# A change to a kernel

A Trainium2 kernel in raw Bass. Each change is traced through the code before it is run; then its result is given, and at the end why.

## The inputs

The reference program's inputs, by name, type and shape:

~~~text
x: float32 [4, 512, 128]
ctx_1024: float32 [4, 77, 128]
L0_ffn_gate_w: float32 [128, 8]
L0_ffn_bias: float32 [8]
L0_ffn_up_w: float32 [8, 128, 512]
L0_ffn_up_b: float32 [8, 512]
L0_ffn_down_w: float32 [8, 512, 128]
L0_ffn_down_b: float32 [8, 128]
L0_ffn_sw_up: float32 [128, 512]
L0_ffn_sb_up: float32 [512]
L0_ffn_sw_down: float32 [512, 128]
L0_ffn_sb_down: float32 [128]
~~~

## The kernel

This version passes the check below. Parts that the changes do not touch are left out, as marked.

~~~python
from contextlib import ExitStack
import concourse.bass as bass
from concourse import mybir
F32 = mybir.dt.float32
F16 = mybir.dt.float16
BF16 = mybir.dt.bfloat16
U32 = mybir.dt.uint32
ALU = mybir.AluOpType
ACT = mybir.ActivationFunctionType
AX_X = mybir.AxisListType.X
P = 128
B, S, H = 4, 512, 128
SMALL = 77
TILES = B * S // P
TPB = S // P
BLOCKS = 16
W = S // BLOCKS
STEPS = SMALL + BLOCKS - 1
# ... lines 19 to 22 left out
PER = 3
QS = -(-(SMALL + 1) // PER)
ABOVE = PER * QS - SMALL
GROUP = 32
# ... lines 27 to 37 left out
E, TOP = 8, 2
I = 4 * H
NCH = I // P
SLOTS = 2
Y_SLOTS = 4
HALVES = 2
ET = 2 * P
PARTS = ET // P
TILES_EACH = B * S // ET
CAPACITY = B * S + ET
PAD_ROW = E * CAPACITY
POOL_PATH = B - 1
# ... lines 50 to 55 stand in the diff
    with ExitStack() as stack:
        def sb(name, shape, dt=F32):
            return stack.enter_context(nc.sbuf_tensor(name, shape, dt))
        def sem(name):
            return stack.enter_context(nc.semaphore(name))
        banks = [stack.enter_context(nc.psum_tensor(f"bank{i}", [P, 512], F32)) for i in range(8)]
        arena_a = sb("arena_a", [P, STEPS * (W + 1)])
        arena_b = sb("arena_b", [P, max((STEPS + 1) * (W + 1), (B - 1) * NCH * S // 2)])
        arena_c = sb("arena_c", [P, STEPS * (W + 1)])
# ... lines 65 to 68 left out
        best = arena_c[0:LANES, :].rearrange("l (s w) -> l s w", w=W + 1)
# ... lines 70 to 79 left out
        x_sb = sb("x_sb", [P, TILES, H])
        ctx_sb = sb("ctx_sb", [SMALL, B, H])
        ident = sb("ident", [P, P])
        ones = sb("ones", [P, SMALL])
# ... lines 84 to 87 left out
        stats = sb("stats", [P, TILES, 6])
        mv = sb("mv", [P, TILES, 2])
        sd = sb("sd", [P, TILES])
        rstd = sb("rstd", [P, TILES])
        shift = sb("shift", [P, TILES])
        row_and_place = sb("row_and_place", [P, TILES, H + 2])
        y = row_and_place[:, :, 0:H]
        row_hi = row_and_place[:, :, 0:H // 2].bitcast(F16)
        row_lo = row_and_place[:, :, H // 2:H].bitcast(F16)
# ... lines 97 to 100 left out
        ctxsq = sb("ctxsq", [SMALL, H])
# ... lines 102 to 105 left out
        x2 = sb("x2", [P, TILES, H])
        padding = sb("padding", [P, PARTS, H + 2])
        def piece(n):
            return arena_d[:, n * I:(n + 1) * I] if n < D_PIECES else arena_g[:, (n - D_PIECES) * I:(n - D_PIECES + 1) * I]
        exits = arena_b[:, 0:PER * S].bitcast(F16).rearrange("p (k s) -> p k s", k=PER)
        def halves(arena, first, n=1):
            return arena[:, first * S // 2:(first + n) * S // 2].bitcast(F16)
        targets = [halves(arena_b, 2 * PER + k) for k in range(PER)]
        stays = [halves(arena_c, k) for k in range(PER)]
        lowered = [halves(arena_c, PER + k) for k in range(PER)]
        below = halves(arena_c, 2 * PER)
# ... lines 117 to 126 left out
        ctx_terms = sb("ctx_terms", [SMALL, TERMS, B, H], BF16)
        minus_small = sb("minus_small", [SMALL, SMALL], BF16)
        up_hi = sb("up_hi", [P, (E + 1) * I], F16)
        up_lo = sb("up_lo", [P, (E + 1) * I], F16)
        down_hi = sb("down_hi", [P, (E + 1) * I], F16)
        down_lo = sb("down_lo", [P, (E + 1) * I], F16)
# ... lines 133 to 137 left out
        up_bias = sb("up_bias", [P, E + 1, NCH])
        tile_bias = sb("tile_bias", [P, EXPERT_TILES, NCH])
        shared_b = sb("shared_b", [P, 1])
        gatesT = sb("gatesT", [P, TILES * E])
        same_token = sb("same_token", [P, TILES, E])
        logits = sb("logits", [P, TILES, E])
        score = sb("score", [P, TILES, E])
        score2 = sb("score2", [P, TILES, E])
        top = sb("top", [P, TOP, TILES])
        is_top = sb("is_top", [P, TILES, E])
        met = sb("met", [P, TILES, E])
        pick = sb("pick", [P, TOP, TILES, E])
        picked = sb("picked", [P, TILES, E], F16)
        denom = sb("denom", [P, TILES])
        part = sb("part", [P, TOP, TILES, E])
        gates = sb("gates", [P, TILES, E])
        not_earlier = sb("not_earlier", [P, P], F16)
        ones16 = sb("ones16", [P, P], F16)
        carry_on = [sb(f"carry_on{i}", [P, E, t1 - t0]) for i, (t0, t1) in enumerate(ROUTED)]
        first_row = sb("first_row", [P, len(ROUTED) + 1, E])
        thresholds = sb("thresholds", [P, E, TILES_EACH])
        tile_no = sb("tile_no", [P, EXPERT_TILES])
# ... lines 160 to 184 stand in the diff
                n *= m
            n = n // 2 if dt == F16 else n
            view = arena[:, start:start + n]
            view = view.bitcast(F16) if dt == F16 else view
            names = " ".join("abc"[:len(shape)])
            sizes = dict(zip("abc", shape))
            return view.rearrange(f"p ({names}) -> p {names}", **sizes), start + n
        x_flat = x_sb[:].rearrange("p n d -> p (n d)")
        result, at = within(x_flat, 0, (B, TPB, H))
        hid, at = within(arena_f, 0, (SLOTS, HALVES, I * PARTS // HALVES))
        hid_hi, at = within(arena_d, TILES * H, (SLOTS, HALVES, I * PARTS // HALVES), F16)
        shared_hi = [within(arena_b, b * NCH * S // 2, (NCH, S), F16)[0] for b in range(B - 1)]
        shared_hi.append(within(arena_f, 2 * B * S, (NCH, S), F16)[0])
        y_row, at = within(arena_d, at, (Y_SLOTS, PARTS, H))
        S_LAST = at
        xT, at = within(arena_a, TILES * P, (SLOTS, HALVES * ET), F16)
        x_row, at = within(arena_f, B * S, (ROW_HOMES, PARTS * (H + 2)))
        x_row = x_row.rearrange("p k (n d) -> p k n d", n=PARTS)
        hid_lo, at = within(arena_g, 0, (SLOTS, HALVES, I * PARTS // HALVES), F16)
# ... lines 204 to 209 left out
        row_and_place2, at = within(arena_c, 0, (TILES, H + 2))
        weight = row_and_place[:, :, H + 1], row_and_place2[:, :, H + 1]
        peak = sb("peak", [P, B, TPB])
        peak_eps = sb("peak_eps", [P, B, TPB])
        inv_peak = sb("inv_peak", [P, B, TPB])
        dist_dram = nc.dram_tensor("dist_dram", (DRAM_ROWS, PITCH), F32, kind="Internal")
        choice_dram = nc.dram_tensor("choice_dram", (DRAM_ROWS, CHOICE_PITCH), F16, kind="Internal")
        sorted_dram = nc.dram_tensor("sorted_dram", (PAD_ROW + ET, H + 2), F32, kind="Internal")
        expert_dram = nc.dram_tensor("expert_dram", (TOP * B * S, H), F32, kind="Internal")
# ... lines 219 to 226 left out
        pool_step = sem("pool_step")
# ... lines 228 to 293 left out
        route = sem("route")
# ... lines 295 to 297 left out
        gates_ready = sem("gates_ready")
        gatesT_in_psum = sem("gatesT_in_psum")
        gatesT_ready = sem("gatesT_ready")
        bias_cleared = sem("bias_cleared")
        bias_in = sem("bias_in")
        slots_ready = sem("slots_ready")
# ... lines 304 to 310 stand in the diff
        second_places = sem("second_places")
        second_in = [sem(f"second_in{b}") for b in range(B)]
        pool_held = sem("pool_held")
        path_by_pool = sem("path_by_pool")
        x_row_in = [sem(f"x_row_in{k}") for k in range(ROW_HOMES)]
        xT_in_psum = sem("xT_in_psum")
# ... lines 317 to 352 left out
        def batch_tiles(b):
            return slice(b * TPB, (b + 1) * TPB)
        def group_list(g):
            return list(range(g * TPB, (g + 1) * TPB))
        def skewed(dram, s0, s1):
            return bass.AP(tensor=dram, offset=(PAD + s0 - (BLOCKS - 1)) * PITCH + B * S - W,
                           ap=[[PITCH - W, LANES], [PITCH, s1 - s0], [1, W]])
        def matrix_rows(dram, r0, r1, b0=0, b1=B, c0=0, c1=S):
            return bass.AP(tensor=dram, offset=(PAD + r0 + BLOCKS * b0) * PITCH + (B - 1 - b0) * S + c0,
# ... lines 362 to 364 left out
        def skewed_choice(s0, s1):
            return bass.AP(tensor=choice_dram, offset=(PAD + s0 - (BLOCKS - 1)) * CHOICE_PITCH + CHOICE_PITCH - 2 * W,
                           ap=[[CHOICE_PITCH - 2 * W, LANES], [CHOICE_PITCH, s1 - s0], [1, 2 * W]])
        def choice_rows(b, q0, q1):
            return bass.AP(tensor=choice_dram,
                           offset=(PAD + PER * q0 - ABOVE + BLOCKS * b) * CHOICE_PITCH + (B - 1 - b) * 2 * S,
                           ap=[[PER * CHOICE_PITCH, q1 - q0], [CHOICE_PITCH, PER], [1, 2 * S]])
        above_first = bass.AP(tensor=choice_dram, offset=(PAD - ABOVE) * CHOICE_PITCH + (B - 1) * 2 * S,
# ... lines 373 to 378 left out
        def read_results(engine, k):
            for b in range(B):
                first = k * B * S + b * S
# ... lines 382 to 388 left out
        def summed(n):
            return banks[n // TPB][:, n % TPB * H:(n % TPB + 1) * H]
        def walk(engine, b, meet):
            at, kept, word = [slice(0, 1)], 0, slice(0, 1)
            for n in range(1, QS):
                q = QS - n
                bits = engine.value_load(exits[b * GROUP + q:b * GROUP + q + 1, 0, word].bitcast(mybir.dt.uint16))
                column = bits & (2 * S - 2)
                word = bass.ds(column, 1)
                at.append(bass.ds(column, 1))
# ... lines 399 to 409 left out
        def _(sp):
# ... lines 411 to 413 left out
            for r0 in (-PAD, SMALL):
                sp.dma_start(matrix_rows(dist_dram, r0, r0 + PAD), big[:].unsqueeze(1).to_broadcast([PAD, B, S])
# ... lines 416 to 421 left out
            for k, (s0, s1) in enumerate(zip(DIST_BOUNDS, DIST_BOUNDS[1:])):
# ... lines 423 to 429 left out
            for e in range(E + 1):
                sp.dma_start(piece(2 * e), up_w[e] if e < E else sw_up).then_inc(stage_ld[e], 16)
                sp.dma_start(piece(2 * e + 1).rearrange("p (c d) -> p c d", d=H),
# ... lines 433 to 446 left out
            sp.wait_ge(choice_out[1], 16)
            read_rows(sp, 1, range(B))
            ship(2)
            ship(3)
            for k in (2, 3):
# ... lines 452 to 458 stand in the diff
                rows = sorted_dram.ap()[first, :].rearrange("(p n) d -> p n d", n=PARTS)
                sp.dma_start(rows, padding[:]).then_inc(pads_out, 16)
            sp.wait_ge(ffn_const_ready, 1)
            pad(slice(PAD_ROW, PAD_ROW + ET))
            for b in range(B):
                if b:
                    sp.wait_ge(row_lo_ready, b)
                else:
                    sp.wait_ge(row_lo_by_pool, 1)
                sp.dma_start(row_and_place2[:, batch_tiles(b), 0:H], row_and_place[:, batch_tiles(b), 0:H]
                             ).then_inc(second_in[b], 16)
            sp.wait_ge(ends_ready, 1)
# ... lines 471 to 479 stand in the diff
                load(j, j % ROW_HOMES)
                if j == ROW_HOMES:
                    sp.wait_ge(bias_cleared, 1)
                if j >= ROW_HOMES and j < ROW_HOMES + TILES:
                    t = j - ROW_HOMES
                    sp.dma_start(bias_of_tile[t * E:(t + 1) * E, t * H:(t + 1) * H], down_b).then_inc(bias_in, 16)
            for k in range(Y_SLOTS):
                sp.wait_ge(y_row_out[k], 16 * PARTS * len(range(k, EXPERT_TILES, Y_SLOTS)))
# ... lines 488 to 493 left out
        def _(pool):
            pool.memset(ident[:], 0.0).then_inc(pool_step, 1)
            pool.memset(ones[:], 1.0)
            pool.memset(eps[:], EPS)
            pool.wait_ge(pool_step, 1)
            pool.affine_select(out=ident[:], in_=ident[:], compare_op=ALU.not_equal, fill=1.0, base=0,
                               pattern=[[-1, P]], channel_multiplier=1).then_inc(const_ready, 1)
# ... lines 501 to 503 left out
            pool.memset(ends[:], 0.0).then_inc(pool_step, 1)
            pool.wait_ge(pool_step, 2)
            pool.affine_select(out=ends[:], in_=ends[:], compare_op=ALU.not_equal, fill=1.0, base=1 - BLOCKS,
                               pattern=[[-BLOCKS, B]], channel_multiplier=1).then_inc(pads_ready, 1)
# ... lines 508 to 510 left out
            pool.memset(of_batch[:, B - 1:B], -1.0).then_inc(pool_step, 1)
            pool.iota(columns[:], pattern=[[2, S]], base=1 - LOW, channel_multiplier=0,
                      allow_small_or_imprecise_dtypes=True)
            pool.wait_ge(pool_step, 3)
            pool.affine_select(out=own_q[:], in_=own_q[:], compare_op=ALU.not_equal, fill=1.0, base=0,
                               pattern=[[-GROUP, B], [-1, QS]], channel_multiplier=1)
            pool.affine_select(out=own_row[:], in_=own_row[:], compare_op=ALU.not_equal, fill=1.0, base=2,
                               pattern=[[-PER * GROUP, B], [-1, SMALL + 6]], channel_multiplier=PER)
            pool.affine_select(out=of_batch[:], in_=of_batch[:], compare_op=ALU.is_ge, fill=0.0, base=0,
                               pattern=[[-GROUP, B]], channel_multiplier=1).then_inc(pool_step, 1)
            pool.wait_ge(pool_step, 4)
            pool.affine_select(out=of_batch[:], in_=of_batch[:], compare_op=ALU.is_ge, fill=0.0, base=GROUP - 1,
                               pattern=[[GROUP, B]], channel_multiplier=-1)
            pool.tensor_tensor(own_q[:, 0:2], own_q[:, 0:2], own_q[:, 2:4], ALU.add)
            pool.tensor_tensor(own_row[:, 0:2], own_row[:, 0:2], own_row[:, 2:4], ALU.add).then_inc(pool_step, 1)
            pool.wait_ge(pool_step, 5)
            pool.tensor_tensor(own_q[:, 0], own_q[:, 0], own_q[:, 1], ALU.add)
            pool.tensor_tensor(own_row[:, 0], own_row[:, 0], own_row[:, 1], ALU.add).then_inc(walk_const_ready, 1)
# ... lines 529 to 533 left out
            pool.memset(ones16[:], 1.0)
            for kept in carry_on:
                pool.memset(kept[:], 1.0)
            pool.iota(thresholds[:], pattern=[[CAPACITY, E], [ET, TILES_EACH]], base=0, channel_multiplier=0,
                      allow_small_or_imprecise_dtypes=True)
            pool.iota(first_row[:, 0], pattern=[[CAPACITY, E]], base=0, channel_multiplier=0,
# ... lines 540 to 547 stand in the diff
            pool.memset(same_token[:, :, 0], 0.0)
            pool.iota(padding[:, :, H].bitcast(U32), pattern=[[0, PARTS]], base=TOP * B * S, channel_multiplier=0)
            pool.affine_select(out=ident16[:], in_=ident16[:], compare_op=ALU.not_equal, fill=1.0, base=0,
                               pattern=[[-1, P]], channel_multiplier=1)
            pool.affine_select(out=not_earlier[:], in_=not_earlier[:], compare_op=ALU.is_ge, fill=-1.0, base=-1,
                               pattern=[[1, P]], channel_multiplier=-1).then_inc(ffn_const_ready, 1)
            pool.affine_select(out=scale_up[:], in_=scale_up[:], compare_op=ALU.not_equal, fill=WSCALE, base=0,
                               pattern=[[-1, P]], channel_multiplier=1)
            pool.affine_select(out=minus_one[:], in_=minus_one[:], compare_op=ALU.not_equal, fill=-1.0, base=0,
                               pattern=[[-1, P]], channel_multiplier=1).then_inc(split_const_ready, 1)
            pool.wait_ge(small_hi, 1)
            pool.tensor_tensor(gate_lo[:], gate_ld[:], gate_hi[:], ALU.subtract).then_inc(weights_ready, 1)
# ... lines 560 to 562 left out
            def meet(q, column):
                group = slice(GROUP, 2 * GROUP)
                return pool.tensor_copy(met_at[group, q, :].unsqueeze(2), exits[group, :, column])
# ... lines 566 to 572 left out
            pool.tensor_tensor(held[:, POOL_PATH], held[:, POOL_PATH], columns[0:SMALL], ALU.subtract).then_inc(pool_held, 1)
            pool.wait_ge(pool_held, 2)
            pool.tensor_scalar(on_path[:, POOL_PATH], held[:, POOL_PATH], 0.0, None, ALU.is_equal).then_inc(path_by_pool, 1)
            pool.iota(row_and_place2[:, :, H].bitcast(U32), pattern=[[P, TILES]], base=B * S, channel_multiplier=1
                      ).then_inc(second_places, 1)
            pool.wait_ge(row_hi_ready, 1)
            pool.tensor_tensor(row_lo[:, batch_tiles(0)], y2[:, batch_tiles(0), :], row_hi[:, batch_tiles(0)], ALU.subtract
# ... lines 580 to 597 stand in the diff
                    place_of = x_row[:, j % ROW_HOMES, n, H:H + 1].bitcast(U32)
                    pool.indirect_dma_start(
                        out=expert_dram.ap(), in_=y_row[:, j % Y_SLOTS, n, :], in_offset=None,
                        out_offset=bass.IndirectOffsetOnAxis(ap=place_of, axis=0),
                        bounds_check=TOP * B * S - 1, oob_is_err=False
                    ).then_inc(y_row_out[j % Y_SLOTS], 16)
        @block.scalar
        def _(act):
# ... lines 606 to 629 left out
            act.activation(up_bias[:].rearrange("p e c -> p (e c)"), banks[0][:, 0:(E + 1) * NCH], ACT.Copy
# ... lines 631 to 633 left out
            for n in range(2 * (E + 1) + 1):
                if n < 2 * (E + 1):
                    hi = up_hi if n % 2 == 0 else down_hi
                    act.wait_ge(stage_ld[n // 2], 32)
                    act.activation(hi[:, n // 2 * I:(n // 2 + 1) * I], piece(n), ACT.Copy, scale=WSCALE
                                   ).then_inc(halves_hi, 1)
                if n:
                    lo = up_lo if n % 2 == 1 else down_lo
                    act.wait_ge(rest_in_psum, n)
                    act.activation(lo[:, (n - 1) // 2 * I:((n - 1) // 2 + 1) * I], banks[SPLIT_BANKS[(n - 1) % 2]][:],
# ... lines 644 to 653 left out
            def keep(to, row, a, scale, done):
                act.activation(to.rearrange("p (k c) -> p k c", c=W), row_choice[:, row, :, a, :], ACT.Copy, scale=scale
                               ).then_inc(done, 1)
# ... lines 657 to 661 left out
            def meet(q, column):
                group = slice(0, GROUP)
                return act.activation(met_at[group, q, :].unsqueeze(2), exits[group, :, column], ACT.Copy)
# ... lines 665 to 682 left out
            def high_rows(g):
                act.wait_ge(y2_ready, TPB * (g + 1))
# ... lines 685 to 709 left out
            def shared():
# ... lines 711 to 714 left out
                for n in range(B * NCH):
# ... lines 716 to 719 left out
                    act.activation(shared_g[:, n % 2, :], banks[S_UP_BANKS[n % 2]][:], ACT.Gelu,
                                   bias=up_bias[:, E, n % NCH:n % NCH + 1], scale=1.0 / WSCALE).then_inc(s_gelu_done, 1)
# ... lines 722 to 724 left out
                    if n == NCH - 1:
                        act.wait_ge(gatesT_in_psum, 1)
                        act.activation(gatesT[:], banks[GATES_BANK][:, 0:TILES * E], ACT.Copy).then_inc(gatesT_ready, 1)
# ... lines 728 to 761 left out
            for k in range(Y_SLOTS):
                act.wait_ge(y_row_out[k], 16 * PARTS * len(range(k, EXPERT_TILES, Y_SLOTS)))
# ... lines 764 to 770 left out
        def _(pe):
# ... lines 772 to 776 left out
            for b in range(B + 1):
                if b < B:
                    for n in range(TPB):
                        pe.wait_ge(y_ready, b * TPB + n + 1)
# ... lines 781 to 825 left out
            for end in range(2):
                o = banks[BOUNDS_BANK][0:SMALL, end * B:(end + 1) * B]
                for k in range(PER):
                    first = 2 + end + ABOVE - k
# ... lines 830 to 847 left out
            def ask_gate(g):
                pe.wait_ge(y2T_lo_ready, g + 1)
                for n, t in enumerate(group_list(g)):
                    cols = slice(t * P, (t + 1) * P)
# ... lines 852 to 856 left out
            def count_rows(i):
                t0, t1 = ROUTED[i]
                n = E * (t1 - t0)
                pe.wait_ge(picked_ready, i + 1)
                chosen = picked[:, t0:t1].rearrange("p n e -> p e n")
# ... lines 862 to 881 left out
            def shared_up(b, c):
# ... lines 883 to 887 left out
                w = slice(E * I + c * P, E * I + (c + 1) * P)
                t = slice(b * S, (b + 1) * S)
                three_passes(banks[S_UP_BANKS[n % 2]][:], up_hi[:, w], up_lo[:, w], yT_hi[:, t], yT_lo[:, t],
                             True, True).then_inc(s_up_done, 1)
            def shared_down(b):
# ... lines 893 to 897 left out
                for c in range(NCH):
                    w = slice(E * I + c * P, E * I + (c + 1) * P)
# ... lines 900 to 902 left out
            def shared():
                for b in range(B + 2):
                    if b < B:
                        for c in range(NCH):
                            shared_up(b, c)
                            if b == 0 and c == 1:
                                count_rows(1)
                    if b == 0:
                        pe.wait_ge(gates_ready, 1)
                        pe.transpose(banks[GATES_BANK][:, 0:TILES * E], gates[:].rearrange("p n e -> p (n e)"), ident[:]
# ... lines 913 to 919 stand in the diff
                for half in range(HALVES):
                    for n in range(PARTS):
                        mm = pe.matmul(banks[XT_BANKS[k]][:, half * ET + n * P:half * ET + (n + 1) * P],
                                       x_row[:, home, n, half * H // 2:(half + 1) * H // 2].bitcast(F16), ident16[:],
# ... lines 924 to 945 stand in the diff
                                          down_hi[:, w], down_lo[:, w], c == 0, c == NCH - 1)
                mm.then_inc(y_done, 1)
            shared()
            pe.wait_ge(accT_ready, B)
            for j in range(SLOTS):
                turn(j, j)
            for j in range(EXPERT_TILES + SLOTS):
                if j >= SLOTS:
                    down(j - SLOTS, j % SLOTS)
                if j < EXPERT_TILES:
                    up(j, j % SLOTS)
                if j + SLOTS < EXPERT_TILES:
                    turn(j + SLOTS, j % SLOTS)
            pe.wait_ge(gelu_done, EXPERT_TILES * HALVES)
            pe.wait_ge(gatesT_ready, 1)
            pe.wait_ge(bias_in, 16 * TILES)
# ... lines 962 to 965 left out
            for b in range(B):
                pe.wait_ge(by_token_in[b], 16 * TOP)
                for k in range(TOP):
                    mm = pe.matmul(banks[b][:], ident[:], by_token[k][:, b * S:(b + 1) * S], start=False,
                                   stop=k == TOP - 1)
                mm.then_inc(total_in_psum, 1)
        @block.vector
        def _(dve):
            def norm_stats(src, tiles, done, stats_sem, var_sem):
                for n in tiles:
                    ins = dve.bn_stats(stats[:, n, :], src(n))
                ins.then_inc(stats_sem, 1)
                dve.wait_ge(stats_sem, done + 1)
                for n in tiles:
                    ins = dve.bn_aggr(mv[:, n, :], stats[:, n, :])
                ins.then_inc(var_sem, 1)
            def norm_apply(src, b, sd_sem, rstd_sem, y_sem):
# ... lines 983 to 986 left out
                for n in range(b * TPB, (b + 1) * TPB):
                    ins = dve.tensor_scalar(y[:, n, :], src[:, n, :], mv[:, n, 0:1], rstd[:, n:n + 1],
                                            ALU.subtract, ALU.mult)
                    if y_sem is y_ready:
                        ins.then_inc(y_sem, 1)
                if y_sem is not y_ready:
                    ins.then_inc(y_sem, 1)
            for b in range(B + 1):
                if b < B:
                    dve.wait_ge(x_in[b], 16)
                    norm_stats(lambda n: x_sb[:, n, :], range(b * TPB, (b + 1) * TPB), b, stats_ready, var_ready)
# ... lines 998 to 1000 left out
            for b in range(B):
                dve.wait_ge(d2_in_psum, b + 1)
                dve.tensor_scalar(dist[:, b, :], banks[4 + b][0:SMALL, :], aa[:, b:b + 1], 0.0, ALU.add, ALU.max
                                  ).then_inc(d2_ready, 1)
            dve.wait_ge(pads_ready, 1)
            dve.tensor_reduce(end_lane[:], ends[:], AX_X, ALU.max).then_inc(lanes_ready, 1)
            dve.wait_ge(lanes_ready, 1)
            dve.tensor_scalar(dsk[:, :, 0], best[:, :, 0], end_lane[:, 0:1], None, ALU.mult).then_inc(lanes_ready, 1)
            dve.tensor_scalar(cost[:, 0, 0:1], end_lane[:, 0:1], -BIG, BIG, ALU.mult, ALU.add
# ... lines 1010 to 1012 left out
            for s in range(STEPS):
# ... lines 1014 to 1024 left out
                dve.tensor_tensor_scan(cost[:, s + 1, :], best[:, s, :], dsk[:, s, :], edge[:, s % 2:s % 2 + 1],
                                       ALU.min, ALU.add).then_inc(cost_ready, 1)
# ... lines 1027 to 1030 left out
            def lift(row, src, to, done):
                dve.wait_ge(lowered_ready, row)
                dve.tensor_tensor(below, src, lowered[row], ALU.add).then_inc(table_step, 1)
                dve.wait_ge(table_step, done + 1)
                dve.tensor_tensor(below[:, 1:S], below[:, 1:S], src[:, 0:S - 1], ALU.max).then_inc(table_step, 1)
                dve.wait_ge(table_step, done + 2)
# ... lines 1037 to 1060 left out
            for n in range(1, QS):
                q = QS - n
                bits = dve.value_load(exits[2 * GROUP + q:2 * GROUP + q + 1, 0, word].bitcast(mybir.dt.uint16))
                column = bits & (2 * S - 2)
# ... lines 1065 to 1070 left out
                if n == 6:
                    dve.wait_ge(table_step, 9)
                    dve.tensor_tensor(below, reach[2], lowered[2], ALU.add).then_inc(table_step, 1)
# ... lines 1074 to 1093 left out
            dve.tensor_tensor(met_own[back], banks[WALK_BANK][back, 0:QS * PER].rearrange("p (q k) -> p k q", k=PER),
                              own(back), ALU.mult).then_inc(met_step, 1)
            dve.wait_ge(met_step, 2)
            dve.tensor_reduce(met_sum[:], met_own[:], AX_X, ALU.add).then_inc(met_step, 1)
            dve.wait_ge(met_step, 3)
            dve.tensor_tensor(met_batch[:], met_sum[:].unsqueeze(2).to_broadcast([P, PER, B]),
                              of_batch[:].unsqueeze(1).to_broadcast([P, PER, B]), ALU.mult).then_inc(met_ready, 1)
# ... lines 1101 to 1107 left out
            def trace(b):
                dve.wait_ge(held_ready, b + 1)
                dve.tensor_tensor(on_path[:, b], held[:, b], columns[0:SMALL], ALU.is_equal).then_inc(on_path_ready, 1)
# ... lines 1111 to 1114 left out
            def rest_stats(g):
                for t in group_list(g)[2:]:
                    ins = dve.bn_stats(stats[:, t, :], summed(t))
                ins.then_inc(stats2_ready, 1)
                dve.wait_ge(stats2_ready, g + 1)
                for t in group_list(g):
                    ins = dve.bn_aggr(mv[:, t, :], stats[:, t, :])
                ins.then_inc(var2_ready, 1)
            def low_rows(g):
                dve.wait_ge(row_hi_ready, g + 1)
                dve.tensor_tensor(row_lo[:, batch_tiles(g)], y2[:, batch_tiles(g), :], row_hi[:, batch_tiles(g)],
                                  ALU.subtract).then_inc(row_lo_ready, 1)
# ... lines 1127 to 1133 left out
            def turned_low(g):
                dve.wait_ge(y2T_hi_ready, g + 1)
                dve.tensor_tensor(tiles_of_yT(yT_lo, g), banks[4 + g][:].rearrange("p (b t) -> p b t", t=P),
                                  tiles_of_yT(yT_hi, g), ALU.subtract).then_inc(y2T_lo_ready, 1)
            def per_tile(v):
                return v.unsqueeze(2).to_broadcast([P, v.shape[1], E])
            def each_tile(v, n):
                return v.unsqueeze(2).to_broadcast([P, E, n])
            steps = [0]
            def routed(ins, meanwhile=None):
                steps[0] += 1
                ins.then_inc(route, 1)
                if meanwhile:
                    meanwhile()
                dve.wait_ge(route, steps[0])
            def flat(v):
                return v.rearrange("p n e -> p (n e)")
            def keep_logits(g):
                t = batch_tiles(g)
                dve.wait_ge(logits_in_psum, g + 1)
                return dve.scalar_tensor_tensor(
                    logits[:, t], banks[4 + g][:, 0:TPB * E].rearrange("p (n e) -> p n e", e=E), 1.0 / WSCALE,
                    gate_b_sb[:].unsqueeze(1).to_broadcast([P, TPB, E]), ALU.mult, ALU.add)
            def choose(i):
                t = slice(*ROUTED[i])
                dve.wait_ge(score_ready, i + 1)
                for k, sc in enumerate((score, score2)):
                    routed(dve.tensor_reduce(top[:, k, t], sc[:, t], AX_X, ALU.max))
                    routed(dve.tensor_tensor(is_top[:, t], sc[:, t], per_tile(top[:, k, t]), ALU.is_equal))
                    routed(dve.tensor_tensor_scan(flat(met[:, t]), flat(same_token[:, t]), flat(is_top[:, t]), 0.0,
                                                  ALU.mult, ALU.add))
                    routed(dve.scalar_tensor_tensor(pick[:, k, t], met[:, t], 1.0, is_top[:, t], ALU.is_equal, ALU.mult))
                    if k == 0:
                        routed(dve.scalar_tensor_tensor(score2[:, t], pick[:, 0, t], -4.0, score[:, t],
                                                        ALU.mult, ALU.add))
                dve.tensor_tensor(picked[:, t], pick[:, 0, t], pick[:, 1, t], ALU.add).then_inc(picked_ready, 1)
                routed(dve.scalar_tensor_tensor(denom[:, t], top[:, 0, t], 1e-6, top[:, 1, t], ALU.add, ALU.add))
                routed(dve.reciprocal(denom[:, t], denom[:, t]))
                for k in range(TOP):
                    dve.tensor_tensor(weight[k][:, t], top[:, k, t], denom[:, t], ALU.mult)
            def place_rows(i):
                t0, t1 = ROUTED[i]
                t, n = slice(t0, t1), t1 - t0
                o = banks[RANK_BANKS[i]]
                dve.wait_ge(ranks_in_psum, i + 1)
                routed(dve.tensor_tensor_scan(running[i][:].rearrange("p e n -> p (e n)"),
                                              carry_on[i][:].rearrange("p e n -> p (e n)"),
                                              o[:, E * n:2 * E * n], 0.0, ALU.mult, ALU.add))
                routed(dve.tensor_tensor(offset[i][:], o[:, 0:E * n].rearrange("p (e n) -> p e n", e=E), running[i][:],
                                         ALU.add),
                       lambda: dve.tensor_tensor(first_row[:, i + 1], first_row[:, i], running[i][:, :, n - 1], ALU.add
                                                 ).then_inc(aside_ready, 1))
                routed(dve.tensor_tensor(place[:, t].rearrange("p n e -> p e n"), each_tile(first_row[:, i], n),
                                         offset[i][:], ALU.add))
                routed(dve.tensor_tensor(part[:, 0, t], pick[:, 0, t], place[:, t], ALU.mult),
                       lambda: dve.tensor_tensor(part[:, 1, t], pick[:, 1, t], place[:, t], ALU.mult
                                                 ).then_inc(aside_ready, 1))
                with nc.allow_low_precision(reason="one whole number and zeros"):
                    for k in range(TOP):
                        if k:
                            dve.wait_ge(aside_ready, 2 * (i + 1))
                        dve.tensor_reduce(slot[:, k, t], part[:, k, t], AX_X, ALU.add).then_inc(slots_ready, 1)
# ... lines 1196 to 1212 left out
            keep_logits(0).then_inc(logits_ready, 1)
            rest_stats(3)
            choose(0)
            place_rows(0)
            spread(3)
            for g in range(1, B):
# ... lines 1219 to 1227 stand in the diff
            def shared_half(n):
                b, c = n // NCH, n % NCH
                if cast_by_dve(n):
                    dve.wait_ge(s_gelu_done, n + 1)
                    dve.tensor_copy(shared_hi[b][:, c, :], shared_g[:, n % 2, :]).then_inc(s_hi_by_dve, 1)
                    dve.wait_ge(s_hi_by_dve, n // 3)
                else:
                    dve.wait_ge(s_hi_ready, casts_by_act(n))
                dve.tensor_tensor(shared_lo[b][:, c, :], shared_g[:, n % 2, :], shared_hi[b][:, c, :], ALU.subtract
# ... lines 1237 to 1243 stand in the diff
            for k in range(TOP):
                routed(dve.scalar_tensor_tensor(part[:, k], pick[:, k], WSCALE, per_tile(weight[k]),
# ... lines 1246 to 1277 stand in the diff
                    shared_half(13 + c)
            def keep_turned(j, k):
                dve.wait_ge(xT_in_psum, j + 1)
                dve.tensor_copy(xT[:, k, :], banks[XT_BANKS[k]][:]).then_inc(xT_by_dve, 1)
            def hid_halves(j, k):
                for m in range(HALVES):
# ... lines 1284 to 1286 left out
                    dve.tensor_tensor(hid_lo[:, k, m, :], hid[:, k, m, :], hid_hi[:, k, m, :], ALU.subtract
# ... lines 1288 to 1290 left out
            for j in range(EXPERT_TILES):
                hid_halves(j, j % SLOTS)
                if j + SLOTS < EXPERT_TILES and j % 2 == 0:
                    keep_turned(j + SLOTS, j % SLOTS)
            def find_peak(b):
                dve.wait_ge(total_in_psum, b + 1)
                dve.tensor_reduce(peak[:, b, :], banks[b][:].rearrange("p (n d) -> p n d", d=H), AX_X, ALU.max,
                                  apply_absolute_value=True).then_inc(peak_ready, 1)
                dve.wait_ge(peak_ready, b + 1)
                dve.tensor_scalar(peak_eps[:, b, :], peak[:, b, :], 1e-6 * WSCALE / OUT_SCALE, None, ALU.add
# ... lines 1301 to 1303 left out
            def add_x2(b):
                dve.wait_ge(scaled_by_act, b + 1)
                dve.tensor_tensor(result[:, b], result[:, b], x2[:, batch_tiles(b), :], ALU.add).then_inc(result_ready, 1)
# ... lines 1307 to 1313 left out
def kernel(**inputs):
# ... lines 1315 to 1323 left out
    args.append(nc.dram_tensor("out_0", (B, S, H), F32, kind="ExternalOutput").ap())
# ... lines 1325 to 1327 left out
~~~

## The check

Each version is built for the chip and then run in the instruction-level simulator with its race detector on. The run must end, and the outputs must be finite and agree with the reference within bounds. A version can fail by a data race, a semaphore race, a deadlock, NaN or inf, wrong values, a read of memory that it has not written, or a refusal by the build. The simulator fills memory that was never written with NaN and refuses most reads of bytes that still belong to an earlier tile.

## Change 1, to the kernel above

~~~diff
--- before.py
+++ after.py
@@ -50,6 +50,8 @@
 ROW_HOMES = 6
 ROUTED = (0, TPB), (TPB, TILES)
 EXPERT_TILES = (TOP * B * S + E * (ET - 1)) // ET
+EARLY_BATCHES = B - 1
+FULL_FIRST = -(-(TOP * EARLY_BATCHES * S - E * (ET - 1)) // ET)
 WSCALE = 256.0
 OUT_SCALE = 0.1
 def build(nc, x, ctx_in, gate_w, gate_b, up_w, up_b, down_w, down_b, sw_up, sb_up, sw_down, sb_down, out):
@@ -160,25 +162,31 @@
         running = [sb(f"running{i}", [P, E, t1 - t0]) for i, (t0, t1) in enumerate(ROUTED)]
         offset = [sb(f"offset{i}", [P, E, t1 - t0]) for i, (t0, t1) in enumerate(ROUTED)]
         exceeds = sb("exceeds", [P, E, TILES_EACH])
-        tiles_of = sb("tiles_of", [P, E])
-        tiles_upto = sb("tiles_upto", [P, E])
-        tiles_before = sb("tiles_before", [P, E])
+        full = sb("full", [P, E, TILES_EACH])
+        full_upto = sb("full_upto", [P, E, TILES_EACH])
+        rest_upto = sb("rest_upto", [P, E, TILES_EACH])
+        ones_each = sb("ones_each", [P, E * TILES_EACH])
+        turn_of = sb("turn_of", [P, E, TILES_EACH])
+        row_from_pad = sb("row_from_pad", [P, E, TILES_EACH])
+        column_of = sb("column_of", [P, E, TILES_EACH])
+        own_turn = sb("own_turn", [P, 1])
+        early_full = sb("early_full", [P, E])
+        found = sb("found", [P, E * TILES_EACH])
+        found2 = sb("found2", [P, E * TILES_EACH])
         place = sb("place", [P, TILES, E])
         slot = sb("slot", [P, TOP, TILES], U32)
-        unused = sb("unused", [P, E])
         end_row = sb("end_row", [1, E], U32)
-        skipped = sb("skipped", [1, EXPERT_TILES, E])
-        tile_row_f = sb("tile_row_f", [1, EXPERT_TILES])
-        tile_row = sb("tile_row", [1, EXPERT_TILES], U32)
-        past = sb("past", [P, EXPERT_TILES, E])
-        started = sb("started", [P, EXPERT_TILES, E])
-        tile_expert_f = sb("tile_expert_f", [1, EXPERT_TILES])
-        tile_expert = sb("tile_expert", [1, EXPERT_TILES], U32)
+        tile_row_f = sb("tile_row_f", [EXPERT_TILES, 1])
+        tile_row = sb("tile_row", [EXPERT_TILES, 1], U32)
+        tile_column = sb("tile_column", [EXPERT_TILES, 1], U32)
+        of_expert = sb("of_expert", [P, EXPERT_TILES, E])
+        biased = sb("biased", [P, EXPERT_TILES, E])
         yT_hi = arena_a[:, 0:TILES * P // 2].bitcast(F16)
         yT_lo = arena_a[:, TILES * P // 2:TILES * P].bitcast(F16)
         by_token = arena_b[:, 0:TILES * H], arena_c[:, 0:TILES * H]
         accT = arena_d[:, 0:B * S]
         bias_of_tile = arena_a[:, 0:TILES * H]
+        at_turn = arena_c[:, TILES * (H + 2):TILES * (H + 2) + EXPERT_TILES * TILES_EACH]
         def within(arena, start, shape, dt=F32):
             n = 1
             for m in shape:
@@ -304,7 +312,8 @@
         ends_ready = sem("ends_ready")
         table_ready = sem("table_ready")
         pads_out = sem("pads_out")
-        scattered = sem("scattered")
+        early_scattered = sem("early_scattered")
+        late_scattered = sem("late_scattered")
         row_hi_ready = sem("row_hi_ready")
         row_lo_by_pool = sem("row_lo_by_pool")
         row_lo_ready = sem("row_lo_ready")
@@ -452,7 +461,7 @@
                 sp.wait_ge(choice_out[k], 16)
                 read_rows(sp, k, range(B // 2))
             def load(j, k):
-                first = sp.value_load(tile_row[0:1, j:j + 1], min_val=0, max_val=PAD_ROW)
+                first = sp.value_load(tile_row[j:j + 1, 0:1], min_val=0, max_val=PAD_ROW)
                 sp.dma_start(x_row[:, k], sorted_dram.ap()[bass.ds(first, ET), :].rearrange("(p n) d -> p n d", n=PARTS)
                              ).then_inc(x_row_in[k], 16)
             def pad(first):
@@ -471,9 +480,11 @@
             for e in range(E):
                 pad(bass.ds(sp.value_load(end_row[0:1, e:e + 1], min_val=0, max_val=PAD_ROW - ET), ET))
             sp.wait_ge(table_ready, 2)
-            sp.wait_ge(pads_out, 16 * (E + 1))
-            sp.wait_ge(scattered, 16 * TOP * TILES)
+            sp.wait_ge(early_scattered, 16 * TOP * EARLY_BATCHES * TPB)
             for j in range(EXPERT_TILES):
+                if j == FULL_FIRST:
+                    sp.wait_ge(pads_out, 16 * (E + 1))
+                    sp.wait_ge(late_scattered, 16 * TOP * (B - EARLY_BATCHES) * TPB)
                 if j >= ROW_HOMES:
                     done = j - ROW_HOMES
                     sp.wait_ge(y_row_out[done % Y_SLOTS], 16 * PARTS * (done // Y_SLOTS + 1))
@@ -540,8 +551,15 @@
                       allow_small_or_imprecise_dtypes=True)
             pool.iota(row_and_place[:, :, H].bitcast(U32), pattern=[[P, TILES]], base=0, channel_multiplier=1)
             pool.memset(ident16[:], 0.0)
-            pool.iota(tile_no[:], pattern=[[1, EXPERT_TILES]], base=0, channel_multiplier=0,
-                      allow_small_or_imprecise_dtypes=True).then_inc(pool_step, 1)
+            pool.iota(tile_no[:], pattern=[[1, EXPERT_TILES]], base=1, channel_multiplier=0,
+                      allow_small_or_imprecise_dtypes=True)
+            pool.iota(row_from_pad[:], pattern=[[CAPACITY, E], [ET, TILES_EACH]], base=-PAD_ROW, channel_multiplier=0,
+                      allow_small_or_imprecise_dtypes=True)
+            pool.iota(column_of[:], pattern=[[I, E], [0, TILES_EACH]], base=0, channel_multiplier=0,
+                      allow_small_or_imprecise_dtypes=True)
+            pool.iota(own_turn[:], pattern=[[0, 1]], base=1, channel_multiplier=1,
+                      allow_small_or_imprecise_dtypes=True)
+            pool.memset(ones_each[:], 1.0).then_inc(pool_step, 1)
             pool.wait_ge(pool_step, 6)
             for kept in carry_on:
                 pool.memset(kept[:, :, 0], 0.0)
@@ -580,18 +598,25 @@
                                ).then_inc(row_lo_by_pool, 1)
             pool.wait_ge(second_places, 1)
             pool.wait_ge(row_lo_by_pool, 1)
-            for i, (t0, t1) in enumerate(ROUTED):
-                for k, src in enumerate((row_and_place, row_and_place2)):
-                    pool.wait_ge(slots_ready, TOP * i + k + 1)
-                    for t in range(t0, t1):
-                        if k and t % TPB == 0:
-                            pool.wait_ge(second_in[t // TPB], 16)
-                        elif t and t % TPB == 0:
-                            pool.wait_ge(row_lo_ready, t // TPB)
-                        pool.indirect_dma_start(
-                            out=sorted_dram.ap(), in_=src[:, t, :], in_offset=None,
-                            out_offset=bass.IndirectOffsetOnAxis(ap=slot[:, k, t:t + 1], axis=0)
-                        ).then_inc(scattered, 16)
+            def scatter(k, tiles, done):
+                for t in tiles:
+                    if k and t % TPB == 0:
+                        pool.wait_ge(second_in[t // TPB], 16)
+                    elif t and t % TPB == 0:
+                        pool.wait_ge(row_lo_ready, t // TPB)
+                    src = row_and_place2 if k else row_and_place
+                    pool.indirect_dma_start(
+                        out=sorted_dram.ap(), in_=src[:, t, :], in_offset=None,
+                        out_offset=bass.IndirectOffsetOnAxis(ap=slot[:, k, t:t + 1], axis=0)
+                    ).then_inc(done, 16)
+            for k in range(TOP):
+                pool.wait_ge(slots_ready, k + 1)
+                scatter(k, range(TPB), early_scattered)
+            for k in range(TOP):
+                pool.wait_ge(slots_ready, TOP + k + 1)
+                scatter(k, range(TPB, EARLY_BATCHES * TPB), early_scattered)
+            for k in range(TOP):
+                scatter(k, range(EARLY_BATCHES * TPB, TILES), late_scattered)
             for j in range(EXPERT_TILES):
                 pool.wait_ge(y_row_ready, j + 1)
                 for n in range(PARTS):
@@ -913,7 +938,7 @@
                                      ).then_inc(gatesT_in_psum, 1)
                     if b >= 2:
                         shared_down(b - 2)
-            expert_reg = [pe.alloc_register(f"expert{k}") for k in range(SLOTS)]
+            column_reg = [pe.alloc_register(f"column{k}") for k in range(SLOTS)]
             def turn(j, k):
                 home = j % ROW_HOMES
                 pe.wait_ge(x_row_in[home], (j // ROW_HOMES + 1) * 16)
@@ -924,22 +949,22 @@
                                        start=True, stop=True)
                 mm.then_inc(xT_in_psum, 1)
             def up(j, k):
-                pe.reg_load(expert_reg[k], tile_expert[0:1, j:j + 1])
-                e = pe.snap(expert_reg[k], min_val=0, max_val=E - 1)
+                pe.reg_load(column_reg[k], tile_column[j:j + 1, 0:1])
+                first = pe.snap(column_reg[k], min_val=0, max_val=(E - 1) * I)
                 pe.wait_ge(xT_by_act if j % 2 else xT_by_dve, j // 2 + 1)
                 for m in range(HALVES):
                     for q in range(NCH // HALVES):
                         c = m * (NCH // HALVES) + q
                         o = banks[UP_BANK + HALVES * k + m][:, q * ET:(q + 1) * ET]
-                        w = bass.ds(e * I + c * P, P)
+                        w = bass.ds(first + c * P, P)
                         mm = three_passes(o, up_hi[:, w], up_lo[:, w], xT[:, k, 0:ET], xT[:, k, ET:2 * ET], True, True)
                     mm.then_inc(up_done, 1)
             def down(j, k):
-                e = pe.snap(expert_reg[k], min_val=0, max_val=E - 1)
+                first = pe.snap(column_reg[k], min_val=0, max_val=(E - 1) * I)
                 pe.wait_ge(hid_ready, j * HALVES + HALVES)
                 for n in range(PARTS):
                     for c in range(NCH):
-                        w = bass.ds(e * I + c * P, P)
+                        w = bass.ds(first + c * P, P)
                         m, q = c // (NCH // HALVES), c % (NCH // HALVES)
                         h = slice(q * ET + n * P, q * ET + (n + 1) * P)
                         mm = three_passes(banks[Y_BANKS[k]][:, n * H:(n + 1) * H], hid_hi[:, k, m, h], hid_lo[:, k, m, h],
@@ -1219,9 +1244,9 @@
                 turned_low(g)
                 ins = keep_logits(g)
             ins.then_inc(logits_ready, 1)
+            low_rows(1)
             choose(1)
             place_rows(1)
-            low_rows(1)
             dve.tensor_copy(end_row[:], first_row[0:1, len(ROUTED)]).then_inc(ends_ready, 1)
             low_rows(2)
             low_rows(3)
@@ -1237,7 +1262,8 @@
                                   ).then_inc(s_hid_ready, 1)
             def every_tile(v):
                 return v.unsqueeze(1).to_broadcast([P, EXPERT_TILES, E])
-            tile_nos = tile_no[:].unsqueeze(2).to_broadcast([P, EXPERT_TILES, E])
+            def all_of(v):
+                return v[:].rearrange("p e i -> p (e i)")
             dve.wait_ge(slots_ready, TOP * len(ROUTED))
             shared_half(0)
             shared_half(1)
@@ -1246,32 +1272,44 @@
                                                 ALU.mult, ALU.mult))
             dve.tensor_tensor(gates[:], part[:, 0], part[:, 1], ALU.add).then_inc(gates_ready, 1)
             shared_half(2)
+            early_end = running[1][:, :, EARLY_BATCHES * TPB - TPB - 1]
+            early_rows = first_row[:, 1]
             routed(dve.tensor_tensor(exceeds[:], each_tile(first_row[:, len(ROUTED)], TILES_EACH), thresholds[:],
                                      ALU.is_gt), lambda: shared_half(3))
-            routed(dve.tensor_reduce(tiles_of[:], exceeds[:], AX_X, ALU.add), lambda: shared_half(4))
-            routed(dve.tensor_tensor_scan(tiles_upto[:], ones[:, 0:E], tiles_of[:], 0.0, ALU.mult, ALU.add),
-                   lambda: dve.tensor_scalar(unused[:], tiles_of[:], -float(ET), float(CAPACITY), ALU.mult, ALU.add))
-            routed(dve.tensor_tensor(past[:], every_tile(tiles_upto[:]), tile_nos, ALU.is_le),
+            routed(dve.tensor_tensor(early_full[:], early_rows, early_end, ALU.add), lambda: shared_half(4))
+            routed(dve.scalar_tensor_tensor(full[:], each_tile(early_full[:], TILES_EACH), 1.0 - ET, thresholds[:],
+                                            ALU.add, ALU.is_gt))
+            routed(dve.tensor_tensor(exceeds[:], exceeds[:], full[:], ALU.subtract),
+                   lambda: dve.tensor_tensor_scan(all_of(full_upto), ones_each[:], all_of(full), 0.0, ALU.mult, ALU.add))
+            routed(dve.tensor_tensor_scan(all_of(rest_upto), ones_each[:], all_of(exceeds), 0.0, ALU.mult, ALU.add),
                    lambda: shared_half(5))
-            routed(dve.tensor_tensor(tiles_before[:], tiles_upto[:], tiles_of[:], ALU.subtract),
-                   lambda: shared_half(6))
-            routed(dve.tensor_tensor(skipped[:], past[0:1], unused[0:1].unsqueeze(1).to_broadcast([1, EXPERT_TILES, E]),
-                                     ALU.mult), lambda: shared_half(7))
-            routed(dve.tensor_reduce(tile_expert_f[:], past[0:1], AX_X, ALU.add), lambda: shared_half(8))
-            routed(dve.tensor_reduce(tile_row_f[:], skipped[:], AX_X, ALU.add),
-                   lambda: dve.tensor_scalar(tile_expert[:], tile_expert_f[:], float(E - 1), None, ALU.min
-                                             ).then_inc(table_ready, 1))
-            routed(dve.scalar_tensor_tensor(tile_row_f[:], tile_no[0:1], float(ET), tile_row_f[:], ALU.mult, ALU.add),
-                   lambda: shared_half(9))
-            dve.tensor_scalar(tile_row[:], tile_row_f[:], float(PAD_ROW), None, ALU.min).then_inc(table_ready, 1)
-            shared_half(10)
-            routed(dve.tensor_tensor(started[:], every_tile(tiles_before[:]), tile_nos, ALU.is_le),
-                   lambda: shared_half(11))
-            routed(dve.tensor_tensor(started[:], started[:], past[:], ALU.subtract), lambda: shared_half(12))
+            routed(dve.scalar_tensor_tensor(rest_upto[:], rest_upto[:], full_upto[:, E - 1, TILES_EACH - 1:TILES_EACH],
+                                            exceeds[:], ALU.add, ALU.mult),
+                   lambda: dve.tensor_tensor(full[:], full[:], full_upto[:], ALU.mult))
+            routed(dve.tensor_tensor(turn_of[:], rest_upto[:], full[:], ALU.add), lambda: shared_half(6))
+            rows = slice(0, EXPERT_TILES)
+            routed(dve.scalar_tensor_tensor(found[rows], all_of(turn_of)[rows], own_turn[rows, 0:1],
+                                            all_of(row_from_pad)[rows], ALU.is_equal, ALU.mult),
+                   lambda: dve.scalar_tensor_tensor(found2[rows], all_of(turn_of)[rows], own_turn[rows, 0:1],
+                                                    all_of(column_of)[rows], ALU.is_equal, ALU.mult))
+            with nc.allow_low_precision(reason="one whole number and zeros"):
+                routed(dve.tensor_reduce(tile_row_f[:], found[rows], AX_X, ALU.add),
+                       lambda: dve.tensor_reduce(tile_column[:], found2[rows], AX_X, ALU.add).then_inc(table_ready, 1))
+            dve.tensor_scalar(tile_row[:], tile_row_f[:], float(PAD_ROW), None, ALU.add).then_inc(table_ready, 1)
+            shared_half(7)
+            shared_half(8)
+            turns = at_turn.rearrange("p (j i) -> p j i", i=TILES_EACH)
+            for e in range(E):
+                routed(dve.tensor_tensor(turns, turn_of[:, e].unsqueeze(1).to_broadcast([P, EXPERT_TILES, TILES_EACH]),
+                                         tile_no[:].unsqueeze(2).to_broadcast([P, EXPERT_TILES, TILES_EACH]), ALU.is_equal))
+                routed(dve.tensor_reduce(of_expert[:, :, e], turns, AX_X, ALU.add))
+                if e % 2 and e < E - 1:
+                    shared_half(9 + e // 2)
+            shared_half(12)
             dve.wait_ge(up_bias_ready, 1)
             for c in range(NCH):
-                routed(dve.tensor_tensor(past[:], started[:], every_tile(up_bias[:, 0:E, c]), ALU.mult))
-                ins = dve.tensor_reduce(tile_bias[:, :, c], past[:], AX_X, ALU.add)
+                routed(dve.tensor_tensor(biased[:], of_expert[:], every_tile(up_bias[:, 0:E, c]), ALU.mult))
+                ins = dve.tensor_reduce(tile_bias[:, :, c], biased[:], AX_X, ALU.add)
                 ins.then_inc(tile_bias_ready, 1)
                 dve.wait_ge(tile_bias_ready, c + 1)
                 if c < NCH - 1:
~~~

### Trace

1. The diff, in order.
 - Constants: EARLY_BATCHES and FULL_FIRST.
 - SBUF: `full`, `full_upto`, `rest_upto`, `ones_each`, `turn_of`, `row_from_pad`, `column_of`, `own_turn`, `early_full`, `found`, `found2`, `tile_column`, `of_expert` and `biased` added. `tile_row_f` and `tile_row` become [23, 1]. `at_turn` is a view of arena_c.
 - Semaphores: `scattered` splits into `early_scattered` and `late_scattered`.
 - SP: `load` reads `tile_row` by partition. The pads and late-scatter waits move to j == FULL_FIRST.
 - Pool constants: four iotas and one memset, ending in the same `pool_step` increment.
 - Pool scatters: reordered into three groups.
 - PE: the register holds a column in place of an expert number.
 - DVE: `low_rows(1)` moves earlier, and the tile table is rebuilt.

2. Constants. EXPERT_TILES = (2·4·512 + 8·255)//256 = 6136//256 = 23, and TILES_EACH = 2048/256 = 8, so E·TILES_EACH = 64. FULL_FIRST = ceil((3072 − 2040)/256) = ceil(4.03) = 5. Does every input give at least 5 full early tiles? 3072 early rows lie in 8 experts, each leaving at most 255 outside full tiles, so at least 1032 rows are in full tiles, which makes at least 5. The bound holds.

3. Which tiles count as full? `full` is `early_full - 255 > thresholds`; with threshold 256·i this means 256·(i+1) ≤ early rows, the right test. `early_end` takes index 3·4−4−1 = 7 of `running[1]`, covering tiles 4 to 11, and `first_row[:, 1]` covers tiles 0 to 3. Both include the CAPACITY base once, as the thresholds do. `running[1]` was routed, and `first_row[:, 1]` is behind `aside_ready`. The values are sound.

4. Scatter counts. Early: each k gives 4 tiles, then 8, so 2·12·16 = 384 increments; SP waits 16·2·3·4 = 384. Late: 2·4·16 = 128; SP waits 16·2·1·4 = 128. Do loads 0 to 4 touch bytes that late scatters or pads write? Full early tiles hold only early rows, and pads start at each expert's end row. The old code already left pads and scatters unordered in the same DRAM tensor, at disjoint rows. Closed by the full-tile test of step 3.

5. Pool order. Does a scatter wait for something that waits on it? In the second early group, k=0 meets `row_lo_ready` 1 and 2 at tiles 4 and 8, and k=1 meets `second_in[1]` and `second_in[2]`. Those come from `low_rows(1)` and `low_rows(2)`, neither of which needs the scatters in the printed lines. The late group waits `row_lo_ready` 3 and `second_in[3]`. No cycle appears.

6. `at_turn` starts at 16·130 = 2080 and takes 23·8 = 184 floats, ending at 2264. `arena_c` has 92·33 = 3036. `row_and_place2` ends at 2080 and `by_token[1]` at 2048; `below` spans 6·256 = 1536 to 1792. No overlap with these.

7. Registers. `tile_column` is at most 7·512 = 3584, which is the `max_val` (E−1)·I. Empty turns (no match) give column 0 and row 0 + PAD_ROW, the padding tile. `found` compares `turn_of` with `own_turn` = partition + 1, and row j holds turn j+1. Values agree. PE reads after `x_row_in`, which follows SP's `table_ready` wait of 2; the two table writes still give 2.

8. DVE hazards. The helper is `ins.then_inc(route, 1)`, then `meanwhile()`, then `dve.wait_ge(route, steps[0])`. The wait thus covers `ins` and what precedes it, but not the instruction issued by `meanwhile`. The Trainium skill (VectorE: DVE Perf Modes) states that the drain between Vector instructions does not make a same-engine read-after-write safe. Each lambda's output must be followed to its first read.

9. First lambda: the scan into `full_upto` from `full`. `full` was routed before it. The next routed instruction is the `rest_upto` scan, which reads `exceeds` (waited) and not `full_upto`. Its wait comes before the `scalar_tensor_tensor` that reads `full_upto`. Does waiting on a later instruction cover the scan? The skill's PSUM page calls VectorE's queue strict FIFO, and the old table relied on the same with `unused`, written in a lambda and read two routed steps later. This one is covered by the intervening wait.

10. Second lambda: take route value R for the step
 `routed(dve.scalar_tensor_tensor(rest_upto[:], ...), lambda: dve.tensor_tensor(full[:], full[:], full_upto[:], ALU.mult))`.
 Issue order on DVE is: the `rest_upto` instruction with increment to R; the multiply writing `full`, with no increment; the wait for route ≥ R; then
 `routed(dve.tensor_tensor(turn_of[:], rest_upto[:], full[:], ALU.add), ...)`.
 Is the multiply finished when `turn_of` reads `full`? The wait is met by the instruction before the multiply, so it says nothing of the multiply. No semaphore is incremented by the multiply, no shared half with its own waits stands between, and the reader is the next DVE engine instruction. The read of `full` is an unordered read-after-write over [128, 64] fp32. Nothing in the printed lines closes it.

11. Do the older lambdas leave the same gap? In `place_rows` the asides write `first_row[:, i + 1]`, not read by the next step, and `part[:, 1, t]`, read only after `dve.wait_ge(aside_ready, 2 * (i + 1))`. The older code separates each such pair, so step 10 is a new kind of pair.

12. Third lambda: `found2` is written after `found`, and the wait covers `found`. Then the reduce into `tile_row_f` is issued, and its lambda immediately issues the reduce of `found2[rows]`, before the next wait. One DVE instruction stands between writer and reader, but no semaphore wait covers the writer. The skill reports that one intervening instruction removed stale reads on silicon, yet that gives no semaphore order. A second unordered pair.

13. The rest, briefly. `tile_row` reads the routed `tile_row_f`. In the `at_turn` loop both steps are routed, so `turns` is not rewritten before its reduce ends. `of_expert` and `biased` follow waits.

14. Forecast. The counts, bounds and values hold. What stands is the read of `full` by `turn_of` directly behind its writer, present on every schedule since both sit in one queue, and after it the `found2` read. The race detector should meet the first one as a data race before any wrong table is used.

Verdict before the run: it fails with a data race (chance of passing: 6 in 100).

### Result

The version failed with a data race.

~~~text
RaceCondition: Single-core race (core 0)
READ(full) without proper synchronization with prior op WRITE(full) which is DVE instruction #685, but this READ is only synchronized with DVE instructions through #684.
Prior Instruction I-7049 : DVE TensorTensor out=[dt.float32@full_set:[[64, 128], [1, 64]]] in=[dt.float32@full_set:[[64, 128], [1, 64]], dt.float32@full_upto_set:[[64, 128], [1, 64]]] op=AluOpType.mult 
Current Instruction I-7051 : DVE TensorTensor wait:S[route]>=38 out=[dt.float32@turn_of_set:[[64, 128], [1, 64]]] in=[dt.float32@rest_upto_set:[[64, 128], [1, 64]], dt.float32@full_set:[[64, 128], [1, 64]]] op=AluOpType.add  update:S[route]++1
~~~

## Trying a fix

Steps 10 and 12 found it. DVE #685 (I-7049) is the lambda's multiply into `full`. I-7051, `turn_of`, waits for route 38, which covers DVE instructions only through #684, the `rest_upto` instruction. The `found2` lambda has the same gap. Each aside must precede its counted instruction.

~~~diff
--- before.py
+++ after.py
@@ -1284,13 +1284,13 @@
             routed(dve.tensor_tensor_scan(all_of(rest_upto), ones_each[:], all_of(exceeds), 0.0, ALU.mult, ALU.add),
                    lambda: shared_half(5))
+            dve.tensor_tensor(full[:], full[:], full_upto[:], ALU.mult)
             routed(dve.scalar_tensor_tensor(rest_upto[:], rest_upto[:], full_upto[:, E - 1, TILES_EACH - 1:TILES_EACH],
-                                            exceeds[:], ALU.add, ALU.mult),
-                   lambda: dve.tensor_tensor(full[:], full[:], full_upto[:], ALU.mult))
+                                            exceeds[:], ALU.add, ALU.mult))
             routed(dve.tensor_tensor(turn_of[:], rest_upto[:], full[:], ALU.add), lambda: shared_half(6))
             rows = slice(0, EXPERT_TILES)
+            dve.scalar_tensor_tensor(found2[rows], all_of(turn_of)[rows], own_turn[rows, 0:1],
+                                     all_of(column_of)[rows], ALU.is_equal, ALU.mult)
             routed(dve.scalar_tensor_tensor(found[rows], all_of(turn_of)[rows], own_turn[rows, 0:1],
-                                            all_of(row_from_pad)[rows], ALU.is_equal, ALU.mult),
-                   lambda: dve.scalar_tensor_tensor(found2[rows], all_of(turn_of)[rows], own_turn[rows, 0:1],
-                                                    all_of(column_of)[rows], ALU.is_equal, ALU.mult))
+                                            all_of(row_from_pad)[rows], ALU.is_equal, ALU.mult))
             with nc.allow_low_precision(reason="one whole number and zeros"):
                 routed(dve.tensor_reduce(tile_row_f[:], found[rows], AX_X, ALU.add),
~~~

Each aside now stands before the instruction whose `route` increment is awaited, so the wait covers both writers. Their inputs `full_upto` and `turn_of` are already covered by earlier waits. No count or buffer changes. The remaining risk is a fault that the race hid: loads 0 to 4 run beside late scatters into `sorted_dram`, and `at_turn` shares `arena_c` with views partly left out. Chance of passing: 77 in 100.

The patched version passed the check.

The run confirms that the patched version passes the check; it was not run on a chip. The patch cures the fault and keeps the change, giving up only the two asides' place between increment and wait. The `found2` part of the patch was not tested alone. "Each aside must precede its counted instruction" is too strong: a waited increment of its own would also serve. "Each aside now stands before" fits only the two moved ones; the `full_upto` scan stays in its lambda.

## Why change 1 failed

The rule, from the code of `routed` and the message, is that a wait on one DVE compute instruction covers, of DVE's compute instructions, only that one and those before it. The skill's PSUM page calls VectorE's queue strict FIFO, so a writer issued ahead of the counted instruction is covered. Before the change, a later routed wait or a semaphore that the aside itself increments, such as `aside_ready` or `table_ready`, stood between each aside and its reader in the printed lines.

On a chip the harm is unclear and not run. The skill's VectorE page says the drain does not make a same-engine read-after-write safe. The stale reads it measured are a per-partition scalar and a tile's tail read at once, not an equal-shaped stream read from its head.

The trace in hindsight. The right cause was reached. Step 10 decided it, building on step 8's reading of `routed`.

Step 3 is false in "Both include the CAPACITY base once": `first_row` starts from the iota with `CAPACITY` and carries the base, while `running[1]` is added to it as plain counts. The sum holds the base once.

Step 9 is false in "read two routed steps later": after the lambda that wrote `unused` come `past`, `tiles_before` and then `skipped`, so the read is in the third.

Step 12's `found2` pair stood in the failing code, but no run reported it. The patched version lacks it. Steps 5 and 6 speak only for printed lines; the patched version keeps the scatters and `at_turn` they examined, and passes.

To carry over. When work is moved into a callback that a helper issues between its increment and its wait, check whether anything reads or overwrites the callback's output before some wait covers its writer, because the helper's own wait covers only the instruction carrying the increment and those issued before it.
